# A change to a kernel

A Trainium2 kernel in raw Bass. Each change is traced through the code before it is run; then its result is given, and at the end why.

## The inputs

The reference program's inputs, by name, type and shape:

~~~text
x: float32 [6250, 256]
src: int32 [100000]
dst: int32 [100000]
edge_weight: float32 [100000]
L0_gnn_W: float32 [256, 256]
L1_gnn_W1: float32 [256, 128]
L1_gnn_b1: float32 [128]
L1_gnn_g1: float32 [128]
L1_gnn_be1: float32 [128]
L1_gnn_W2: float32 [128, 64]
L1_gnn_b2: float32 [64]
L1_gnn_g2: float32 [64]
L1_gnn_be2: float32 [64]
L1_gnn_Wfc: float32 [448, 256]
L1_gnn_bfc: float32 [256]
L2_gnn_eps: float32 [1]
L2_gnn_w1: float32 [256, 256]
L2_gnn_b1: float32 [256]
L2_gnn_w2: float32 [256, 256]
L2_gnn_b2: float32 [256]
L3_gnn_W: float32 [256, 256]
L3_gnn_b: float32 [256]
L3_gnn_gamma: float32 [256]
L3_gnn_beta: float32 [256]
~~~

## The kernel

This version passes the check below.

~~~python
import concourse.bass as bass
from concourse import mybir
F32 = mybir.dt.float32
BF16 = mybir.dt.bfloat16
I32 = mybir.dt.int32
ALU = mybir.AluOpType
ACT = mybir.ActivationFunctionType
AX = mybir.AxisListType
ET = mybir.EngineType
N = 6250
E = 100000
D = 256
NT = 49
NC = 782
CG = 4
NG = 196
W = 128
AW = 6400
LAST = 6272
RING = 4
EARLY = 6
SRING = 3
AR = N + 128
EPS = 1e-5
ZR0 = 14
ZR = ZR0 + RING * CG
LOADREGS = 14
def rows(t):
    return min(128, N - 128 * t)
def cols(t):
    return slice(128 * t, 128 * t + rows(t))
def chunks(g):
    return min(CG, NC - CG * g)
def copy_of(c):
    return c % 2 if c < EARLY * CG else c % CG
def taken(k, g):
    return sum(copy_of(c) == k for c in range(min(NC, CG * g + CG)))
class Count:
    def __init__(self, nc, name):
        self.sem = nc.alloc_semaphore(name)
        self.n = 0
        self.at = {}
    def on(self, instruction, k=1):
        instruction.then_inc(self.sem, k)
        self.n += k
        return self.n
    def mark(self, t, instruction, k=1):
        self.at[t] = self.on(instruction, k)
    def of(self, engine, t):
        self.by(engine, self.at[t])
    def by(self, engine, value=None):
        value = self.n if value is None else value
        if value > 0:
            engine.wait_ge(self.sem, value)
def build(nc, a, out):
    v, sc, pe, pool, sp = nc.vector, nc.scalar, nc.tensor, nc.gpsimd, nc.sync
    def sb(name, shape, dt=F32):
        return nc.alloc_sbuf_tensor(name, shape, dt)
    def count(name):
        return Count(nc, name)
    accT = sb("accT", [128, 2, AW])
    xT = sb("xT", [128, 2, N])
    degB = sb("degB", [128, AW])
    rows_buf = sb("rows_buf", [128, ZR, D])
    Z = rows_buf[:, 0:ZR0, :]
    G = rows_buf[:, ZR0:ZR, :].rearrange("p (r c) d -> p r c d", c=CG)
    S = sb("S", [128, SRING, CG, W])
    idx = sb("idx", [128, NC], I32)
    early = xT[:, :, :].rearrange("p h n -> p (h n)")
    part = [early[:, 784 * i:784 * i + 784] for i in range(6)]
    tgt = part[0].bitcast(I32)
    srcf, spare, cnt = (q.rearrange("p (g c) -> p g c", c=CG) for q in part[1:4])
    srcA = part[5].rearrange("p (g c) -> p g c", c=CG)
    srch = part[4].bitcast(BF16)[:, 0:784]
    Su = early[:, 4800:5312].bitcast(BF16).rearrange("p (r j w) -> p r j w", r=2, j=CG)
    lower = early[:, 5376:5504]
    identb = early[:, 5504:5568].bitcast(BF16)
    srcl = part[4].bitcast(BF16)[:, 784:1568]
    pidx = sb("pidx", [128, 1])
    wgt = sb("wgt", [128, NG * CG])
    dst0 = sb("dst0", [128, NG, CG])
    cur = sb("cur", [128, NG, CG])
    base0 = sb("base0", [1, NG], I32)
    base = sb("base", [1, NG], I32)
    rnd = sb("rnd", [1, 2], I32)
    XR = sb("XR", [128, 4, D])
    XS = sb("XS", [128, 4, D])
    stat = [sb(f"stat{i}", [128, ZR, 6]) for i in range(2)]
    mv = [sb(f"mv{i}", [128, ZR, 2]) for i in range(2)]
    rstd = [sb(f"rstd{i}", [128, ZR]) for i in range(2)]
    nmr = [sb(f"nmr{i}", [128, ZR]) for i in range(2)]
    bst = sb("bst", [128, 25, 6])
    bmv = sb("bmv", [128, 2])
    bsc = sb("bsc", [128, 4])
    dnm = sb("dnm", [128, NT])
    iota = sb("iota", [128, W])
    ident = sb("ident", [128, 128])
    ones = sb("ones", [1, 128])
    onesb = sb("onesb", [128, 128], BF16)
    epsc = sb("epsc", [128, 1])
    e1 = sb("e1", [128, 1])
    W0 = sb("W0", [128, 2, D])
    W1 = sb("W1", [128, 2, 128])
    W2 = sb("W2", [128, 64])
    Wf = sb("Wf", [128, 3, D])
    Wf3 = sb("Wf3", [64, D])
    M1 = sb("M1", [128, 2, D])
    M2 = sb("M2", [128, 2, D])
    W3 = sb("W3", [128, 2, D])
    vec1 = sb("vec1", [128, 3])
    vec2 = sb("vec2", [64, 3])
    mb1 = sb("mb1", [128, 2])
    rowb = sb("rowb", [128, 2, D])
    l3 = sb("l3", [128, 3, D])
    PS = [nc.alloc_psum_tensor(f"PS{i}", [128, 512], F32) for i in range(8)]
    X1 = nc.dram_tensor("X1", [N, D], F32, kind="Internal").ap()
    X2 = nc.dram_tensor("X2", [N, D], F32, kind="Internal").ap()
    X3 = nc.dram_tensor("X3", [N, D], F32, kind="Internal").ap()
    T1 = nc.dram_tensor("T1", [N, 128], F32, kind="Internal").ap()
    T2 = nc.dram_tensor("T2", [N, 64], F32, kind="Internal").ap()
    T3 = nc.dram_tensor("T3", [N, D], F32, kind="Internal").ap()
    A = nc.dram_tensor("A", [CG * AR, D], F32, kind="Internal").ap()
    s_edge, s_w = count("s_edge"), count("s_w")
    dsti = S[:, 0:2, :, :].bitcast(I32).rearrange("p a b c -> p (a b c)")[:, 0:NG * CG]
    s_edge.on(sp.dma_start(dsti, a["dst"]), 16)
    s_edge.on(sp.dma_start(idx[:, :], a["src"]), 16)
    s_edge.on(sp.dma_start(wgt[:, :], a["edge_weight"]), 16)
    s_zero = [count(f"s_zero{k}") for k in range(CG)]
    halves = lambda ap: ap.rearrange("(k p) n -> p k n", p=128)
    for dst, src in [
        (W0[:, :, :], halves(a["L0_gnn_W"])), (W1[:, :, :], halves(a["L1_gnn_W1"])), (W2[:, :], a["L1_gnn_W2"]),
        (Wf[:, :, :], halves(a["L1_gnn_Wfc"][0:384, :])), (Wf3[:, :], a["L1_gnn_Wfc"][384:448, :]),
        (M1[:, :, :], halves(a["L2_gnn_w1"])), (M2[:, :, :], halves(a["L2_gnn_w2"])), (W3[:, :, :], halves(a["L3_gnn_W"])),
        (vec1[:, :], a["vec1"]), (vec2[:, :], a["vec2"]), (mb1[:, :], a["L2_gnn_b1"]),
        (rowb[:, 0, :], a["L1_gnn_bfc"]), (rowb[:, 1, :], a["L2_gnn_b2"]), (e1[:, :], a["L2_gnn_eps"]),
        (l3[:, 0, :], a["L3_gnn_b"]), (l3[:, 1, :], a["L3_gnn_gamma"]), (l3[:, 2, :], a["L3_gnn_beta"]),
    ]:
        s_w.on(sp.dma_start(dst, src), 16)
    s_cst, s_d = count("s_cst"), count("s_d")
    def link(ins):
        s_d.on(ins)
        s_d.by(v)
    iti = S[:, 2, 0, :].bitcast(I32)
    s_io = count("s_io")
    s_io.on(pool.iota(iti, pattern=[[1, W]], base=0, channel_multiplier=0))
    pi32 = S[:, 2, 1, 0:1].bitcast(I32)
    s_io.on(pool.iota(pi32, pattern=[[0, 1]], base=0, channel_multiplier=1))
    s_io.on(pool.memset(accT[:, :, :], 0.0))
    s_io.on(pool.memset(lower[:, :], 1.0))
    s_io.on(pool.memset(ident[:, :], 0.0))
    s_io.by(pool)
    s_cst.on(pool.affine_select(out=ident[:, :], in_=ident[:, :], compare_op=ALU.not_equal, fill=1.0, base=0,
                                pattern=[[-1, 128]], channel_multiplier=1))
    s_cst.on(pool.affine_select(out=lower[:, :], in_=lower[:, :], compare_op=ALU.is_gt, fill=0.0, base=0,
                                pattern=[[-1, 128]], channel_multiplier=1))
    s_cst.by(pool)
    pool.tensor_copy(identb[:, :], ident[:, :])
    pool.memset(ones[:, :], 1.0)
    pool.memset(onesb[:, :], 1.0)
    pool.memset(epsc[:, :], EPS)
    s_cst.on(pool.memset(degB[:, :], 1.0))
    zeros = accT[:, :, :].rearrange("p h n -> p (h n)")
    s_io.by(sp)
    for k in range(CG):
        s_zero[k].on(sp.dma_start(A[AR * k:AR * k + 6272, :].rearrange("(p r) d -> p (r d)", p=128), zeros[:, 0:49 * D]), 16)
        s_zero[k].on(sp.dma_start(A[AR * k + 6272:AR * k + AR, :], zeros[0:AR - 6272, 0:D]), 16)
    s_mn, s_par, s_rnd = count("s_mn"), count("s_par"), count("s_rnd")
    red = Z.rearrange("p a b -> p (a b)")
    mnB, mxB, mnN, mxN = (red[:, 256 * i:256 * i + NG] for i in range(4))
    big = red[:, 1024:1024 + NG * CG].rearrange("p (g c) -> p g c", c=CG)
    s_edge.by(v)
    link(v.tensor_copy(dst0[:, :, :], dsti.rearrange("p (g c) -> p g c", c=CG)))
    link(v.tensor_scalar(big, dst0[:, :, :], 0.0, 1.0e6, ALU.is_lt, ALU.mult))
    link(v.tensor_tensor(big, big, dst0[:, :, :], ALU.add))
    link(v.tensor_reduce(mnN, big, AX.X, ALU.min))
    link(v.tensor_scalar(mnN, mnN, -1.0, None, ALU.mult))
    s_mn.on(v.tensor_reduce(mxN, dst0[:, :, :], AX.X, ALU.max))
    s_mn.by(pool)
    RMAX = bass.bass_isa.ReduceOp.max
    s_par.on(pool.partition_all_reduce(mnB, mnN, 128, RMAX))
    s_par.on(pool.partition_all_reduce(mxB, mxN, 128, RMAX))
    s_par.by(v)
    link(v.tensor_scalar(mnB, mnB, -1.0, None, ALU.mult))
    link(v.tensor_tensor(dst0[:, :, :], dst0[:, :, :], mnB.unsqueeze(2).broadcast_to([128, NG, CG]), ALU.subtract))
    link(v.tensor_scalar(base0[:, :], mnB[0:1, :], float(LAST), None, ALU.min))
    link(v.tensor_tensor(mxN, mxB, mnB, ALU.subtract))
    link(v.tensor_reduce(rnd[:, 0:1], mxN[0:1, :], AX.X, ALU.max))
    link(v.tensor_scalar(rnd[:, 1:2], rnd[:, 0:1], 7, None, ALU.logical_shift_right))
    link(v.tensor_scalar(rnd[:, 0:1], rnd[:, 1:2], 1.0, None, ALU.add))
    s_io.by(v)
    link(v.tensor_copy(iota[:, :], iti))
    link(v.tensor_copy(pidx[:, :], pi32))
    tmpi = red[:, 2048:2048 + NC].bitcast(I32)
    link(v.memset(srcf[:, :, :], 0.0))
    link(v.memset(cnt[:, :, :], 0.0))
    srcv = srcf[:, :, :].rearrange("p g c -> p (g c)")[:, 0:NC]
    link(v.tensor_copy(srcv, idx[:, :]))
    link(v.tensor_scalar(tmpi, idx[:, :], 63, None, ALU.bitwise_and))
    link(v.tensor_copy(srcl[:, 0:NC], tmpi))
    link(v.tensor_tensor(tmpi, idx[:, :], tmpi, ALU.subtract))
    link(v.tensor_copy(srch[:, 0:NC], tmpi))
    link(v.tensor_scalar(pidx[:, :], pidx[:, :], float(N), None, ALU.add))
    link(v.tensor_copy(srcA[:, :, :], srcf[:, :, :]))
    for c in range(NG * CG):
        if copy_of(c) and (c < EARLY * CG):
            v.tensor_scalar(srcA[:, c // CG, c % CG:c % CG + 1], srcf[:, c // CG, c % CG:c % CG + 1], float(AR * copy_of(c)), None, ALU.add)
    for j in range(1, CG):
        v.tensor_scalar(srcA[:, EARLY:NG, j:j + 1], srcf[:, EARLY:NG, j:j + 1], float(AR * j), None, ALU.add)
    s_rnd.on(v.tensor_scalar(spare[:, :, :], srcf[:, :, :], -1.0, pidx[:, 0:1], ALU.mult, ALU.add))
    LOOP = [ET.Pool, ET.PE, ET.DVE]
    LOOP0 = LOOP + [ET.Activation, ET.SP]
    for e in (pool, pe, v, sc, sp):
        s_rnd.by(e)
        s_cst.by(e)
        s_w.by(e)
        s_d.by(e)
    R = nc.values_load(rnd[0:1, 0:1], engines=LOOP0, min_val=1, max_val=1 << 20,
                       skip_runtime_bounds_check_because="worked out from the edges")
    s_g = [nc.alloc_semaphore(f"s_g{i}") for i in range(RING)]
    s_S = nc.alloc_semaphore("s_S")
    s_pe = nc.alloc_semaphore("s_pe")
    s_acc = nc.alloc_semaphore("s_acc")
    s_endp = nc.alloc_semaphore("s_endp")
    s_ende = nc.alloc_semaphore("s_ende")
    s_gop = nc.alloc_semaphore("s_gop")
    s_goe = nc.alloc_semaphore("s_goe")
    s_agg = count("s_agg")
    def aggregate(table, width, acc, weighted):
        H = max(1, width // 128)
        F = min(128, width)
        link(v.tensor_copy(cur[:, :, :], dst0[:, :, :]))
        link(v.tensor_copy(base[:, :], base0[:, :]))
        with nc.Fori(0, R, engines=LOOP):
            for g in range(NG):
                k = chunks(g)
                if g >= RING:
                    pool.wait_ge(s_pe, g - RING + 1)
                for j in range(k):
                    c = CG * g + j
                    pool.indirect_dma_start(G[:, g % RING, j, 0:width], None, table,
                                            bass.IndirectOffsetOnAxis(idx[:, c:c + 1], 0)).then_inc(s_g[g % RING], 16)
                pe.wait_ge(s_S, g + 1)
                if g >= 2:
                    pe.wait_ge(s_acc, g - 1)
                arrived = sum(16 * chunks(q) for q in range(g % RING, g + 1, RING))
                pe.wait_ge(s_g[g % RING], arrived)
                for h in range(H):
                    for j in range(k):
                        last = pe.matmul(PS[g % 2][0:F, W * h:W * h + W], G[:, g % RING, j, F * h:F * h + F],
                                         S[:, g % SRING, j, :], start=j == 0, stop=j == k - 1)
                last.then_inc(s_pe, 1)
            def onehot(g):
                if g >= SRING:
                    v.wait_ge(s_pe, g - SRING + 1)
                for j in range(chunks(g)):
                    c = CG * g + j
                    if weighted:
                        last = v.tensor_scalar(S[:, g % SRING, j, :], iota[:, :], cur[:, g, j:j + 1], wgt[:, c:c + 1],
                                               ALU.is_equal, ALU.mult)
                    else:
                        last = v.tensor_scalar(S[:, g % SRING, j, :], iota[:, :], cur[:, g, j:j + 1], None, ALU.is_equal)
                last.then_inc(s_S, 1)
            onehot(0)
            for g in range(NG):
                if g % LOADREGS == 0:
                    los = nc.values_load_multi_w_load_instructions(
                        base[0:1, g:g + LOADREGS], engines=[ET.DVE], min_val=0, max_val=LAST,
                        skip_runtime_bounds_check_because="held under LAST")[1]
                if g + 1 < NG:
                    onehot(g + 1)
                v.wait_ge(s_pe, g + 1)
                if g:
                    v.wait_ge(s_acc, g)
                lo = los[g % LOADREGS]
                aw = acc(lo)
                got = PS[g % 2][0:F, 0:W * H]
                if H > 1:
                    got = got.rearrange("p (h w) -> p h w", h=H)
                v.tensor_tensor(aw, got, aw, ALU.add).then_inc(s_acc, 1)
            for i in range(RING):
                pool.wait_ge(s_g[i], sum(16 * chunks(q) for q in range(i, NG, RING)))
            pool.sem_inc(s_endp, 1)
            pe.sem_inc(s_ende, 1)
            v.wait_ge(s_acc, NG)
            v.wait_ge(s_endp, 1)
            v.wait_ge(s_ende, 1)
            for s in [s_S, s_pe, s_acc, s_endp, s_ende]:
                v.sem_clear(s)
            v.tensor_scalar(cur[:, :, :], cur[:, :, :], float(W), None, ALU.subtract).then_inc(s_acc, 1)
            v.tensor_scalar(base[:, :], base[:, :], float(W), float(LAST), ALU.add, ALU.min).then_inc(s_acc, 1)
            v.wait_ge(s_acc, 2)
            v.sem_clear(s_acc)
            v.sem_inc(s_gop, 1)
            pool.wait_ge(s_gop, 1)
            pool.sem_clear(s_gop)
            pool.dma_reset(range(s_g[0].num, s_g[0].num + RING))
            for s in s_g:
                pool.sem_clear(s)
            pool.sem_inc(s_goe, 1)
            pe.wait_ge(s_goe, 1)
            pe.sem_clear(s_goe)
        v.sem_inc(s_agg.sem, 1)
        s_agg.n += 1
    wide = lambda lo: accT[:, :, bass.ds(lo, W)]
    def names(*ns):
        return [count("s_" + n) for n in ns]
    s_ld = [count(f"s_ld{i}") for i in range(4)]
    s_st = [count(f"s_st{i}") for i in range(ZR)]
    s_ts = [count(f"s_ts{i}") for i in range(4)]
    s_al = [count(f"s_al{i}") for i in range(RING)]
    s_mm, s_z, s_nm, s_tp, s_tc, s_xs = names("mm", "z", "nm", "tp", "tc", "xs")
    s_bs, s_ag, s_sq, s_rc, s_nr = ([count(f"s_{n}{i}") for i in range(2)] for n in ("bs", "ag", "sq", "rc", "nr"))
    s_a1, s_a2, s_ta, s_ca, s_h, s_hs, s_hb, s_hc, s_dt, s_q, s_pb = names(
        "a1", "a2", "ta", "ca", "h", "hs", "hb", "hc", "dt", "q", "pb")
    s_bm, s_bb, s_bq, s_ba, s_rl, s_u, s_uc, s_e, s_n1, s_ga, s_be = names(
        "bm", "bb", "bq", "ba", "rl", "u", "uc", "e", "n1", "ga", "be")
    def pipeline(stages):
        stages = sorted(stages, key=lambda x: -x[0])
        for step in range(NT + stages[0][0]):
            for lag, f in stages:
                if 0 <= step - lag < NT:
                    f(step - lag)
    def zs(ring, t):
        return rows_buf[0:rows(t), t % ring, :]
    def residual(src):
        def load(t):
            if t >= 4:
                s_z.of(sp, t - 4)
            s_ld[t % 4].mark(t, sp.dma_start(XR[0:rows(t), t % 4, :], src[cols(t), :]), 16)
        return load
    def multiply(products, ready):
        def f(t):
            ready(t)
            if t >= 2:
                s_z.of(pe, t - 2)
            ops = products(t)
            for i, (l, r) in enumerate(ops):
                ins = pe.matmul(PS[2 + t % 2][0:rows(t), 0:D], l, r, start=i == 0, stop=i == len(ops) - 1)
            s_mm.mark(t, ins)
        return f
    def normalise(lag, ring, w, given, done):
        def bn(t):
            given.of(v, t)
            s_bs[w].mark(t, v.bn_stats(stat[w][0:rows(t), t % ring, :], zs(ring, t)))
        def ag(t):
            s_bs[w].of(v, t)
            s_ag[w].mark(t, v.bn_aggr(mv[w][0:rows(t), t % ring, :], stat[w][0:rows(t), t % ring, :]))
        def root(t):
            k, r = t % ring, rows(t)
            s_ag[w].of(sc, t)
            s_sq[w].mark(t, sc.activation(rstd[w][0:r, k:k + 1], mv[w][0:r, k, 1:2], ACT.Sqrt, bias=epsc[0:r, 0:1]))
        def rec(t):
            k, r = t % ring, rows(t)
            s_sq[w].of(v, t)
            s_rc[w].mark(t, v.reciprocal(rstd[w][0:r, k:k + 1], rstd[w][0:r, k:k + 1]))
        def neg(t):
            k, r = t % ring, rows(t)
            s_rc[w].of(v, t)
            s_nr[w].mark(t, v.scalar_tensor_tensor(nmr[w][0:r, k:k + 1], mv[w][0:r, k, 0:1], -1.0, rstd[w][0:r, k:k + 1],
                                                   ALU.mult, ALU.mult))
        def norm(t):
            k, r = t % ring, rows(t)
            s_nr[w].of(sc, t)
            done.mark(t, sc.activation(zs(ring, t), zs(ring, t), ACT.Identity, scale=rstd[w][0:r, k:k + 1],
                                       bias=nmr[w][0:r, k:k + 1]))
        return [(lag + i, f) for i, f in enumerate((bn, ag, root, rec, neg, norm))]
    def free(ring, t):
        if t >= ring:
            s_st[t % ring].of(v, t - ring)
    def store(ring, dst):
        def f(t):
            s_nm.of(sp, t)
            s_st[t % ring].mark(t, sp.dma_start(dst[cols(t), :], zs(ring, t)), 16)
        return f
    def transpose(src, given):
        def f(t):
            given.of(pe, t)
            if t >= 2:
                s_tc.of(pe, t - 2)
            x, r = src(t), rows(t)
            for h in range(2):
                ins = pe.transpose(PS[4 + t % 2][:, 128 * h:128 * h + r], x[:, 128 * h:128 * h + 128], ident[0:r, 0:r])
            s_tp.mark(t, ins)
        return f
    def turned(dst, scale=1.0):
        def f(t):
            s_tp.of(sc, t)
            p = PS[4 + t % 2][:, 0:256].rearrange("p (h w) -> p h w", h=2)[:, :, 0:rows(t)]
            s_tc.mark(t, sc.activation(dst[:, :, cols(t)], p, ACT.Identity, scale=scale))
        return f
    def stored(engine):
        for s in s_st + s_ts:
            s.by(engine)
    def table_rows(lag, table, width, lhs, rhs, ready):
        def mm(t):
            ready(t)
            if t >= 2:
                s_hs.of(pe, t - 2)
            for i in range(len(rhs)):
                ins = pe.matmul(PS[6 + t % 2][0:rows(t), 0:width], lhs(i, t), rhs[i], start=i == 0, stop=i == len(rhs) - 1)
            s_h.mark(t, ins)
        def scale(t):
            r = rows(t)
            s_h.of(sc, t)
            if t >= 4:
                s_ts[t % 4].of(sc, t - 4)
            s_hs.mark(t, sc.activation(XS[0:r, t % 4, 0:width], PS[6 + t % 2][0:r, 0:width], ACT.Identity, scale=dnm[0:r, t:t + 1]))
        def put(t):
            s_hs.of(sp, t)
            s_ts[t % 4].mark(t, sp.dma_start(table[cols(t), :], XS[0:rows(t), t % 4, 0:width]), 16)
        return [(lag, mm), (lag + 1, scale), (lag + 2, put)]
    def first_sums(width, lhs, rhs, init):
        for b in range(13):
            lo, n = 512 * b, min(512, N - 512 * b)
            if b >= 2:
                s_hc.of(pe, b - 2)
            for i in range(len(lhs)):
                ins = pe.matmul(PS[b % 2][0:width, 0:n], lhs[i], rhs(i, lo, n), start=i == 0, stop=i == len(lhs) - 1)
            s_hb.mark(b, ins)
            s_hb.of(v, b)
            s_hc.mark(b, v.tensor_tensor(init[:, lo:lo + n], PS[b % 2][0:width, 0:n], degB[0:width, lo:lo + n], ALU.mult))
        s_hc.by(v)
    def batch_norm(x, F, vec):
        B = 500
        nb = (N + B - 1) // B
        def stats(b):
            s_bb.of(v, b)
            for i in range(2 * b, min(2 * b + 2, 25)):
                ins = v.bn_stats(bst[0:F, i, :], x[:, 250 * i:250 * i + 250])
            s_bq.mark(b, ins)
        s_agg.by(sc)
        for b in range(nb):
            lo, n = B * b, min(B, N - B * b)
            s_bm.mark(b, v.tensor_tensor(x[:, lo:lo + n], x[:, lo:lo + n], degB[0:F, lo:lo + n], ALU.mult))
            s_bm.of(sc, b)
            s_bb.mark(b, sc.activation(x[:, lo:lo + n], x[:, lo:lo + n], ACT.Identity, bias=vec[:, 0:1]))
            if b >= 2:
                stats(b - 2)
        stats(nb - 2)
        stats(nb - 1)
        s_bq.by(v)
        s_ba.on(v.bn_aggr(bmv[0:F, :], bst[0:F, :, :]))
        s_ba.by(sc)
        s_q.on(sc.activation(bsc[0:F, 0:1], bmv[0:F, 1:2], ACT.Sqrt, bias=epsc[0:F, 0:1]))
        s_q.by(v)
        link(v.reciprocal(bsc[0:F, 1:2], bsc[0:F, 0:1]))
        link(v.tensor_tensor(bsc[0:F, 2:3], bsc[0:F, 1:2], vec[:, 1:2], ALU.mult))
        link(v.scalar_tensor_tensor(bsc[0:F, 3:4], bmv[0:F, 0:1], -1.0, bsc[0:F, 2:3], ALU.mult, ALU.mult))
        link(v.tensor_tensor(bsc[0:F, 3:4], bsc[0:F, 3:4], vec[:, 2:3], ALU.add))
        s_d.by(sc)
    def rectify(x, F):
        def f(t):
            if t % 4 == 0:
                lo, n = 128 * t, min(512, N - 128 * t)
                s_rl.mark(t // 4, sc.activation(x[:, lo:lo + n], x[:, lo:lo + n], ACT.Relu, scale=bsc[0:F, 2:3], bias=bsc[0:F, 3:4]))
        return f
    x1T = accT[:, 0, 0:N]
    x2T = accT[0:64, 1, 0:N]
    def spread():
        link(v.tensor_copy(cur[:, :, :], dst0[:, :, :]))
        link(v.tensor_copy(base[:, :], base0[:, :]))
        s_d.by(sp)
        last2 = lambda g: (chunks(g) + 1) // 2
        pairs = lambda g: 2 * g
        with nc.Fori(0, R, engines=LOOP0):
            def load_x(g):
                if g % LOADREGS == 0:
                    spread.los = nc.values_load_multi_w_load_instructions(
                        base[0:1, g:g + LOADREGS], engines=[ET.SP], min_val=0, max_val=LAST,
                        skip_runtime_bounds_check_because="held under LAST")[1]
                if g >= 4:
                    sp.wait_ge(s_Y, 2 * (g - 3))
                sp.dma_start(XR[:, g % 4, :], a["xpad"][bass.ds(spread.los[g % LOADREGS], 128), :]).then_inc(s_x[g % 4], 16)
            def source_rows(g):
                if g >= 2:
                    pe.wait_ge(s_b, g - 1)
                for j in range(chunks(g)):
                    c = CG * g + j
                    o = PS[g % 2][:, 128 * j:128 * j + 128]
                    pe.matmul(o, srch[:, c:c + 1].broadcast_to([128, 128]), identb[:, :], start=True, stop=False)
                    last = pe.matmul(o, srcl[:, c:c + 1].broadcast_to([128, 128]), identb[:, :], start=False, stop=True)
                last.then_inc(s_sr, 1)
            def prepare(g):
                k = chunks(g)
                if g >= 2:
                    v.wait_ge(s_M, g - 1)
                for j in range(k):
                    c = CG * g + j
                    v.tensor_scalar(Su[:, g % 2, j, :], iota[:, :], cur[:, g, j:j + 1], None, ALU.is_equal)
                    v.tensor_scalar(S[:, g % 2, j, :], iota[:, :], cur[:, g, j:j + 1], wgt[:, c:c + 1],
                                    ALU.is_equal, ALU.mult)
                v.wait_ge(s_sr, g + 1)
                v.tensor_tensor(Eq[:, g % 2, 0:k, :], PS[g % 2][:, 0:128 * k].rearrange("p (j e) -> p j e", j=k),
                                srcf[:, g, 0:k].unsqueeze(2).broadcast_to([128, k, 128]), ALU.is_equal).then_inc(s_eq, 1)
                v.wait_ge(s_eq, g + 1)
                for j in range(k):
                    last = v.tensor_tensor_reduce(out=junk[:, j, :], in0=Eq[:, g % 2, j, :], in1=lower[:, :], scale=1.0, scalar=0.0,
                                                  op0=ALU.mult, op1=ALU.add, accum_out=cnt[:, g, j:j + 1])
                last.then_inc(s_cn, 1)
                v.wait_ge(s_cn, 2 * g + 1)
                v.scalar_tensor_tensor(cnt[:, g, 0:k], cnt[:, g, 0:k], 0.0, spare[:, g, 0:k], ALU.is_gt, ALU.mult).then_inc(s_cn, 1)
                v.wait_ge(s_cn, 2 * g + 2)
                v.tensor_tensor(tgt[:, CG * g:CG * g + k], cnt[:, g, 0:k], srcA[:, g, 0:k], ALU.add).then_inc(s_b, 1)
            def routes(g):
                k = chunks(g)
                pe.wait_ge(s_b, g + 1)
                if g >= 2:
                    pe.wait_ge(s_da, g - 1)
                for j in range(k):
                    pe.matmul(PS[6 + g % 2][:, 0:W], onesb[:, :], Su[:, g % 2, j, :], start=j == 0, stop=j == k - 1)
                if g >= 2:
                    pe.wait_ge(s_mc, g - 1)
                for j in range(k):
                    last = pe.matmul(PS[2 + g % 2][:, 128 * j:128 * j + 128], S[:, g % 2, j, :], Eq[:, g % 2, j, :],
                                     start=True, stop=True)
                last.then_inc(s_M, 1)
            def routes_out(g):
                k = chunks(g)
                sc.wait_ge(s_M, g + 1)
                if g >= 2:
                    sc.wait_ge(s_Y, 2 * (g - 1))
                sc.activation(Ms[:, g % 2, 0:128 * k], PS[2 + g % 2][:, 0:128 * k], ACT.Identity).then_inc(s_mc, 1)
            def messages(g):
                pe.wait_ge(s_mc, g + 1)
                pe.wait_ge(s_x[g % 4], 16 * (g // 4 + 1))
                for q in range(2):
                    n = 2 * g + q
                    if n >= 2:
                        pe.wait_ge(s_yc, n - 1)
                    js = [j for j in (2 * q, 2 * q + 1) if j < chunks(g)]
                    for j in js:
                        last = pe.matmul(PS[4 + n % 2][:, D * (j % 2):D * (j % 2) + D], Ms[:, g % 2, 128 * j:128 * j + 128],
                                         XR[:, g % 4, :], start=True, stop=True)
                    if js:
                        last.then_inc(s_Y, 1)
            def messages_out(g):
                if g >= RING:
                    for j in range(CG):
                        if taken(j, g - RING):
                            sc.wait_ge(s_k[j], 16 * taken(j, g - RING))
                for q in range(2):
                    n = 2 * g + q
                    js = [j for j in (2 * q, 2 * q + 1) if j < chunks(g)]
                    if js:
                        sc.wait_ge(s_Y, n + 1)
                        sc.activation(G[:, g % RING, js[0]:js[-1] + 1, :],
                                      PS[4 + n % 2][:, 0:D * len(js)].rearrange("p (j d) -> p j d", j=len(js)),
                                      ACT.Identity).then_inc(s_yc, 1)
            for g in range(NG):
                load_x(g)
            source_rows(0)
            for g in range(NG + 1):
                if g + 1 < NG:
                    source_rows(g + 1)
                if g < NG:
                    routes(g)
                    routes_out(g)
                if g >= 1:
                    messages(g - 1)
                    messages_out(g - 1)
            uses = [0] * CG
            for g in range(NG):
                pool.wait_ge(s_b, g + 1)
                for j in range(chunks(g)):
                    c = CG * g + j
                    if j % 2 == 0:
                        pool.wait_ge(s_yc, 2 * g + j // 2 + 1)
                    n = copy_of(c)
                    if uses[n]:
                        pool.wait_ge(s_k[n], 16 * uses[n])
                    else:
                        s_zero[n].by(pool)
                    uses[n] += 1
                    pool.indirect_dma_start(A, bass.IndirectOffsetOnAxis(tgt[:, c:c + 1], 0), G[:, g % RING, j, :], None,
                                            compute_op=ALU.add).then_inc(s_k[n], 16)
            prepare(0)
            for g in range(NG):
                if g % LOADREGS == 0:
                    los = nc.values_load_multi_w_load_instructions(
                        base[0:1, g:g + LOADREGS], engines=[ET.DVE], min_val=0, max_val=LAST,
                        skip_runtime_bounds_check_because="held under LAST")[1]
                if g + 1 < NG:
                    prepare(g + 1)
                v.wait_ge(s_M, g + 1)
                if g:
                    v.wait_ge(s_da, g)
                dw = degB[:, bass.ds(los[g % LOADREGS], W)]
                v.tensor_tensor(dw, PS[6 + g % 2][:, 0:W], dw, ALU.add).then_inc(s_da, 1)
            for j in range(CG):
                pool.wait_ge(s_k[j], 16 * taken(j, NG - 1))
            for e, s in ((pool, s_end[0]), (pe, s_end[1]), (sc, s_end[2]), (sp, s_end[3])):
                e.sem_inc(s, 1)
                v.wait_ge(s, 1)
            v.wait_ge(s_da, NG)
            for s in s_x + s_end + [s_sr, s_b, s_eq, s_cn, s_M, s_mc, s_Y, s_yc, s_da]:
                v.sem_clear(s)
            v.tensor_scalar(cur[:, :, :], cur[:, :, :], float(W), None, ALU.subtract).then_inc(s_da, 1)
            v.tensor_scalar(base[:, :], base[:, :], float(W), float(LAST), ALU.add, ALU.min).then_inc(s_da, 1)
            v.wait_ge(s_da, 2)
            v.sem_clear(s_da)
            for i, e in ((0, pool), (1, pe), (3, sp)):
                v.sem_inc(s_go[i], 1)
                e.wait_ge(s_go[i], 1)
                e.sem_clear(s_go[i])
            pool.dma_reset(range(s_k[0].num, s_k[0].num + CG))
            for s in s_k:
                pool.sem_clear(s)
            pool.sem_inc(s_go[2], 1)
            sc.wait_ge(s_go[2], 1)
            sc.sem_clear(s_go[2])
        v.sem_inc(s_agg.sem, 1)
        s_agg.n += 1
        pool.sem_inc(s_spread.sem, 1)
        s_spread.n += 1
    s_x = [nc.alloc_semaphore(f"s_x{i}") for i in range(4)]
    s_k = [nc.alloc_semaphore(f"s_k{i}") for i in range(CG)]
    s_end = [nc.alloc_semaphore(f"s_end{i}") for i in range(4)]
    s_go = [nc.alloc_semaphore(f"s_go{i}") for i in range(4)]
    s_sr, s_b, s_eq, s_cn, s_M, s_mc, s_Y, s_yc, s_da = (
        nc.alloc_semaphore(n) for n in ("s_sr", "s_b", "s_eq", "s_cn", "s_M", "s_mc", "s_Y", "s_yc", "s_da"))
    s_spread = count("s_spread")
    Eq = Z[:, 0:4, :].rearrange("p a b -> p (a b)").rearrange("p (r j e) -> p r j e", r=2, j=CG)
    Ms = Z[:, 4:8, :].rearrange("p a b -> p (a b)").rearrange("p (r n) -> p r n", r=2)
    junk = Z[:, 8:10, :].rearrange("p a b -> p (a b)").rearrange("p (j e) -> p j e", j=CG)
    spread()
    s_agg.by(sc)
    s_spread.by(sp)
    s_agg.by(pe)
    s_agg.by(v)
    link(v.memset(dnm[:, :], 0.0))
    s_d.by(sc)
    s_dq, s_dr, s_nq = names("dq", "dr", "nq")
    def load_sums(t):
        r, slot = rows(t), t % RING
        if t >= RING:
            s_ta.of(sp, t - RING)
        s_al[slot].mark(t, sp.dma_start(G[0:r, slot, :, :], A.rearrange("(k n) d -> n k d", k=CG)[cols(t), :, :]), 16)
    def add_pairs(t):
        r, slot = rows(t), t % RING
        s_al[slot].of(pool, t)
        s_a1.mark(t, pool.tensor_tensor(G[0:r, slot, 0:2, :], G[0:r, slot, 0:2, :], G[0:r, slot, 2:4, :], ALU.add))
    def add_last(t):
        r, slot = rows(t), t % RING
        s_a1.of(v, t)
        s_a2.mark(t, v.tensor_tensor(G[0:r, slot, 0, :], G[0:r, slot, 0, :], G[0:r, slot, 1, :], ALU.add))
    def turn_sums(t):
        r, slot = rows(t), t % RING
        s_a2.of(pe, t)
        if t >= 2:
            s_ca.of(pe, t - 2)
        for h in range(2):
            pe.transpose(PS[t % 2][:, 128 * h:128 * h + r], G[0:r, slot, 0, 128 * h:128 * h + 128], ident[0:r, 0:r])
        s_ta.mark(t, pe.matmul(PS[t % 2][0:r, 256:257], degB[0:1, cols(t)], ones[0:1, 0:1], start=True, stop=True))
    def sums_out(t):
        s_ta.of(sc, t)
        p = PS[t % 2][:, 0:256].rearrange("p (h w) -> p h w", h=2)[:, :, 0:rows(t)]
        s_nq.mark(t, sc.activation(dnm[0:rows(t), t:t + 1], PS[t % 2][0:rows(t), 256:257], ACT.Sqrt))
        s_ca.mark(t, sc.activation(accT[:, :, cols(t)], p, ACT.Identity))
    def degree_roots(t):
        s_ta.of(sc, t)
        s_dq.mark(t, sc.activation(degB[:, cols(t)], degB[:, cols(t)], ACT.Sqrt))
    def degree_inverses(t):
        s_nq.of(v, t)
        v.reciprocal(dnm[0:rows(t), t:t + 1], dnm[0:rows(t), t:t + 1])
        s_dq.of(v, t)
        s_dr.mark(t, v.reciprocal(degB[:, cols(t)], degB[:, cols(t)]))
    def add_residual(ring):
        def f(t):
            free(ring, t)
            s_ld[t % 4].of(v, t)
            s_mm.of(v, t)
            s_z.mark(t, v.tensor_tensor(zs(ring, t), PS[2 + t % 2][0:rows(t), 0:D], XR[0:rows(t), t % 4, :], ALU.add))
        return f
    pipeline([(0, load_sums), (2, add_pairs), (3, add_last), (4, turn_sums), (5, sums_out), (5, degree_roots), (6, degree_inverses), (4, residual(a["xpad"])),
              (6, multiply(lambda t: [(accT[:, h, cols(t)], W0[:, h, :]) for h in range(2)], lambda t: s_ca.of(pe, t))),
              (7, add_residual(ZR0))]
             + normalise(8, ZR0, 0, s_z, s_nm)
             + [(14, store(ZR0, X1)), (14, transpose(lambda t: zs(ZR0, t), s_nm)), (15, turned(xT))]
             + table_rows(16, T1, 128, lambda i, t: xT[:, i, cols(t)], [W1[:, 0, :], W1[:, 1, :]], lambda t: (s_tc.of(pe, t), s_dr.of(sc, t))))
    s_dr.by(sc)
    for s in s_ts:
        s.by(pool)
    s_ta.by(pool)
    s_mm.by(v)
    s_ca.by(pe)
    first_sums(128, [W1[:, 0, :], W1[:, 1, :]], lambda i, lo, n: xT[:, i, lo:lo + n], x1T)
    aggregate(T1, 128, lambda lo: accT[:, 0, bass.ds(lo, W)], False)
    batch_norm(x1T, 128, vec1)
    pipeline([(0, rectify(x1T, 128))]
             + table_rows(1, T2, 64, lambda i, t: accT[:, 0, cols(t)], [W2[:, :]], lambda t: s_rl.of(pe, t // 4)))
    for s in s_ts:
        s.by(pool)
    first_sums(64, [W2[:, :]], lambda i, lo, n: accT[:, 0, lo:lo + n], x2T)
    aggregate(T2, 64, lambda lo: accT[0:64, 1, bass.ds(lo, W)], False)
    stored(sp)
    batch_norm(x2T, 64, vec2)
    s_e.on(v.tensor_scalar(e1[:, :], e1[:, :], 1.0, None, ALU.add))
    s_e.by(sc)
    s_e.by(pe)
    def add_bias(t):
        free(ZR, t)
        s_mm.of(v, t)
        s_pb.mark(t, v.tensor_tensor(zs(ZR, t), PS[2 + t % 2][0:rows(t), 0:D], rowb[0:rows(t), 0, :], ALU.add))
    def relu_residual(t):
        s_pb.of(v, t)
        s_ld[t % 4].of(v, t)
        s_z.mark(t, v.scalar_tensor_tensor(zs(ZR, t), zs(ZR, t), 0.0, XR[0:rows(t), t % 4, :], ALU.max, ALU.add))
    def cat(t):
        return [(xT[:, 0, cols(t)], Wf[:, 0, :]), (xT[:, 1, cols(t)], Wf[:, 1, :]), (accT[:, 0, cols(t)], Wf[:, 2, :]),
                (accT[0:64, 1, cols(t)], Wf3[:, :])]
    pipeline([(0, rectify(x2T, 64)), (0, residual(X1)), (1, multiply(cat, lambda t: s_rl.of(pe, t // 4))), (2, add_bias),
              (3, relu_residual)]
             + normalise(4, ZR, 0, s_z, s_nm)
             + [(10, store(ZR, X2)), (10, transpose(lambda t: zs(ZR, t), s_nm)), (11, turned(accT, e1[:, 0:1]))])
    stored(pool)
    s_tp.by(pool)
    s_tc.by(v)
    aggregate(X2, D, wide, True)
    stored(sp)
    s_agg.by(pe)
    def hidden(t):
        if t % 4:
            return
        lo, n = 128 * t, min(512, N - 128 * t)
        for o in range(2):
            i = t // 2 + o
            if i >= 2:
                s_uc.of(pe, i - 2)
            for h in range(2):
                ins = pe.matmul(PS[i % 2][:, 0:n], M1[:, h, 128 * o:128 * o + 128], accT[:, h, lo:lo + n], start=h == 0, stop=h == 1)
            s_u.mark(i, ins)
    def hidden_out(t):
        if t % 4:
            return
        lo, n = 128 * t, min(512, N - 128 * t)
        for o in range(2):
            i = t // 2 + o
            s_u.of(sc, i)
            s_uc.mark(i, sc.activation(xT[:, o, lo:lo + n], PS[i % 2][:, 0:n], ACT.Relu, bias=mb1[:, o:o + 1]))
    def bias_residual(t):
        r = rows(t)
        s_ld[t % 4].of(pool, t)
        s_pb.mark(t, pool.tensor_tensor(XR[0:r, t % 4, :], XR[0:r, t % 4, :], rowb[0:r, 1, :], ALU.add))
    def add_biased(t):
        free(ZR, t)
        s_pb.of(v, t)
        s_mm.of(v, t)
        s_z.mark(t, v.tensor_tensor(zs(ZR, t), PS[2 + t % 2][0:rows(t), 0:D], XR[0:rows(t), t % 4, :], ALU.add))
    def by_degree(t):
        r = rows(t)
        s_nm.of(v, t)
        if t >= 4:
            s_ts[t % 4].of(v, t - 4)
            s_tp.of(v, t - 4)
        s_xs.mark(t, v.tensor_scalar(XS[0:r, t % 4, :], zs(ZR, t), dnm[0:r, t:t + 1], None, ALU.mult))
    def put_table(t):
        s_xs.of(sp, t)
        s_ts[t % 4].mark(t, sp.dma_start(T3[cols(t), :], XS[0:rows(t), t % 4, :]), 16)
    pipeline([(0, hidden), (1, hidden_out), (1, residual(X2)), (3, bias_residual),
              (4, multiply(lambda t: [(xT[:, h, cols(t)], M2[:, h, :]) for h in range(2)], lambda t: s_uc.of(pe, 2 * (t // 4) + 1))),
              (5, add_biased)]
             + normalise(6, ZR, 0, s_z, s_nm)
             + [(12, store(ZR, X3)), (12, by_degree), (13, put_table), (13, transpose(lambda t: XS[0:rows(t), t % 4, :], s_xs)),
                (14, turned(accT))])
    stored(pool)
    s_xs.by(pool)
    s_tc.by(v)
    aggregate(T3, D, wide, False)
    stored(sp)
    s_agg.by(pe)
    def convolved(t):
        r = rows(t)
        free(ZR, t)
        s_mm.of(v, t)
        s_a1.mark(t, v.scalar_tensor_tensor(zs(ZR, t), PS[2 + t % 2][0:r, 0:D], dnm[0:r, t:t + 1], l3[0:r, 0, :], ALU.mult, ALU.add))
    def gamma(t):
        s_n1.of(pool, t)
        s_ga.mark(t, pool.tensor_tensor(zs(ZR, t), zs(ZR, t), l3[0:rows(t), 1, :], ALU.mult))
    def beta(t):
        s_ga.of(pool, t)
        s_be.mark(t, pool.tensor_tensor(zs(ZR, t), zs(ZR, t), l3[0:rows(t), 2, :], ALU.add))
    def relu_residual3(t):
        s_be.of(v, t)
        s_ld[t % 4].of(v, t)
        s_z.mark(t, v.scalar_tensor_tensor(zs(ZR, t), zs(ZR, t), 0.0, XR[0:rows(t), t % 4, :], ALU.max, ALU.add))
    def multiply3(t):
        if t >= 2:
            s_a1.of(pe, t - 2)
        for h in range(2):
            ins = pe.matmul(PS[2 + t % 2][0:rows(t), 0:D], accT[:, h, cols(t)], W3[:, h, :], start=h == 0, stop=h == 1)
        s_mm.mark(t, ins)
    pipeline([(0, multiply3), (1, convolved)] + normalise(2, ZR, 1, s_a1, s_n1)
             + [(9, gamma), (10, beta), (8, residual(X3)), (11, relu_residual3)]
             + normalise(12, ZR, 0, s_z, s_nm) + [(18, store(ZR, out))])
    stored(sp)
_GIVEN = ["xpad", "src", "dst", "edge_weight", "L0_gnn_W", "L1_gnn_W1", "L1_gnn_W2", "L1_gnn_Wfc", "L1_gnn_bfc", "L2_gnn_eps",
          "L2_gnn_w1", "L2_gnn_b1", "L2_gnn_w2", "L2_gnn_b2", "L3_gnn_W", "L3_gnn_b", "L3_gnn_gamma", "L3_gnn_beta",
          "vec1", "vec2"]
def kernel(**inputs):
    import numpy as np
    import concourse.bacc as bacc
    from concourse.bass_utils import run_bass_kernel_spmd
    given = {k: np.asarray(v) for k, v in inputs.items()}
    def by_chunk(x, n, fill):
        full = np.full(128 * n, fill, x.dtype)
        full[:E] = x
        return full.reshape(n, 128).T
    given["src"] = by_chunk(given["src"], NC, 0)
    given["dst"] = by_chunk(given["dst"], NG * CG, -1)
    given["edge_weight"] = by_chunk(given["edge_weight"], NG * CG, 0)
    given["L0_gnn_W"] = given["L0_gnn_W"].T
    given["xpad"] = np.concatenate([given["x"], np.zeros((AW - N, D), given["x"].dtype)])
    given["L3_gnn_W"] = given["L3_gnn_W"].T
    for k in ("L3_gnn_b", "L3_gnn_gamma", "L3_gnn_beta", "L1_gnn_bfc", "L2_gnn_b2"):
        given[k] = np.broadcast_to(given[k], (128, D))
    given["L2_gnn_eps"] = np.broadcast_to(given["L2_gnn_eps"].reshape(1, 1), (128, 1))
    given["L2_gnn_b1"] = given["L2_gnn_b1"].reshape(2, 128).T
    given["vec1"] = np.stack([given["L1_gnn_b1"], given["L1_gnn_g1"], given["L1_gnn_be1"]], axis=1)
    given["vec2"] = np.stack([given["L1_gnn_b2"], given["L1_gnn_g2"], given["L1_gnn_be2"]], axis=1)
    nc = bacc.Bacc("TRN2", target_bir_lowering=False, num_devices=1)
    arrays, args = {}, {}
    for name in _GIVEN:
        x = np.ascontiguousarray(given[name])
        arrays[f"in_{name}"] = x
        args[name] = nc.dram_tensor(f"in_{name}", x.shape, mybir.dt.from_np(x.dtype), kind="ExternalInput").ap()
    out = nc.dram_tensor("out_y", (N, D), F32, kind="ExternalOutput").ap()
    build(nc, args, out)
    r = run_bass_kernel_spmd(nc, [arrays], core_ids=[0])
    return r.results[0]["out_y"]
~~~

## The check

Each version is built for the chip and then run in the instruction-level simulator with its race detector on. The run must end, and the outputs must be finite and agree with the reference within bounds. A version can fail by a data race, a semaphore race, a deadlock, NaN or inf, wrong values, a read of memory that it has not written, or a refusal by the build. The simulator fills memory that was never written with NaN and refuses most reads of bytes that still belong to an earlier tile.

## Change 1, to the kernel above

~~~diff
--- before.py
+++ after.py
@@ -18,7 +18,7 @@
 AW = 6400
 LAST = 6272
 RING = 4
-EARLY = 6
+EARLY = 8
 SRING = 3
 AR = N + 128
 EPS = 1e-5
@@ -126,6 +126,16 @@
     s_edge.on(sp.dma_start(idx[:, :], a["src"]), 16)
     s_edge.on(sp.dma_start(wgt[:, :], a["edge_weight"]), 16)
     s_zero = [count(f"s_zero{k}") for k in range(CG)]
+    s_zr = count("s_zr")
+    zeros = accT[:, 0, 0:7 * D].rearrange("p (q d) -> p q d", d=D)
+    s_zr.on(v.memset(zeros, 0.0))
+    def clear(e, k):
+        s_zr.by(e)
+        to = A[AR * k:AR * k + 6272, :].rearrange("(p r q) d -> p r q d", p=128, r=7)
+        s_zero[k].on(e.dma_start(to, zeros.unsqueeze(1).broadcast_to([128, 7, 7, D])), 16)
+        s_zero[k].on(e.dma_start(A[AR * k + 6272:AR * k + AR, :], zeros[0:AR - 6272, 0, :]), 16)
+    clear(sp, 0)
+    clear(sp, 1)
     halves = lambda ap: ap.rearrange("(k p) n -> p k n", p=128)
     for dst, src in [
         (W0[:, :, :], halves(a["L0_gnn_W"])), (W1[:, :, :], halves(a["L1_gnn_W1"])), (W2[:, :], a["L1_gnn_W2"]),
@@ -145,7 +155,8 @@
     s_io.on(pool.iota(iti, pattern=[[1, W]], base=0, channel_multiplier=0))
     pi32 = S[:, 2, 1, 0:1].bitcast(I32)
     s_io.on(pool.iota(pi32, pattern=[[0, 1]], base=0, channel_multiplier=1))
-    s_io.on(pool.memset(accT[:, :, :], 0.0))
+    s_io.on(pool.memset(accT[:, 0, 7 * D:AW], 0.0))
+    s_io.on(pool.memset(accT[:, 1, :], 0.0))
     s_io.on(pool.memset(lower[:, :], 1.0))
     s_io.on(pool.memset(ident[:, :], 0.0))
     s_io.by(pool)
@@ -159,11 +170,6 @@
     pool.memset(onesb[:, :], 1.0)
     pool.memset(epsc[:, :], EPS)
     s_cst.on(pool.memset(degB[:, :], 1.0))
-    zeros = accT[:, :, :].rearrange("p h n -> p (h n)")
-    s_io.by(sp)
-    for k in range(CG):
-        s_zero[k].on(sp.dma_start(A[AR * k:AR * k + 6272, :].rearrange("(p r) d -> p (r d)", p=128), zeros[:, 0:49 * D]), 16)
-        s_zero[k].on(sp.dma_start(A[AR * k + 6272:AR * k + AR, :], zeros[0:AR - 6272, 0:D]), 16)
     s_mn, s_par, s_rnd = count("s_mn"), count("s_par"), count("s_rnd")
     red = Z.rearrange("p a b -> p (a b)")
     mnB, mxB, mnN, mxN = (red[:, 256 * i:256 * i + NG] for i in range(4))
@@ -462,6 +468,10 @@
         s_d.by(sp)
         last2 = lambda g: (chunks(g) + 1) // 2
         pairs = lambda g: 2 * g
+        for i in range(4):
+            sc.wait_ge(s_x[i], 16)
+        clear(sc, 2)
+        clear(sc, 3)
         with nc.Fori(0, R, engines=LOOP0):
             def load_x(g):
                 if g % LOADREGS == 0:
~~~

### Trace

1. The hunks in order.
 - `EARLY = 8`: alters `copy_of`, `taken`, the `srcA` offsets and `uses` in `spread`.
 - A new block adds semaphore `s_zr`, a Vector memset of `accT[:, 0, 0:1792]`, the helper `clear`, and two calls on sp for copies 0 and 1 of `A`.
 - The pool memset of `accT` is split into `accT[:, 0, 1792:6400]` and `accT[:, 1, :]`.
 - The old zeroing on sp goes, with its `s_io.by(sp)`.
 - In `spread`, before `nc.Fori`, sc waits for each `s_x[i] >= 16`, then clears copies 2 and 3.

2. Is `accT` still wholly initialised? Half 0: Vector writes 0..1791 and pool 1792..6399. Half 1: pool writes 0..6399. The three ranges share no byte, so two engines writing without an order between them do no harm. Columns 6250..6399, which windows with `lo` up to 6272 later read and add to, are in the pool part and stay zero.

3. Shapes in `clear`. `zeros` is [128, 7, 256]; `unsqueeze(1)` gives [128, 1, 7, 256], broadcast to [128, 7, 7, 256]. The destination has 6272 rows = 128 * 7 * 7, so `(p r q) d` with r=7 gives q=7 and the same shape. Per partition the destination is 49 rows * 256 = 12544 contiguous elements, and each is named once. The source has a zero step of count 7 in a free dimension. The Trainium skill's DMA page allows a source to repeat and forbids only repeated destinations. Dim 0 steps one partition, later dims stay in the row. A run is at most 1792 * 4 = 7168 bytes, so descriptor counts (on the order of 128*7/16 = 56 per engine if runs stay whole, and still only 392 per engine by single `A` rows) are far under 65,535.
 The tail: AR = 6378, 6378 - 6272 = 106 rows against `zeros[0:106, 0, :]` = [106, 256]. For k=3 the end is 4*6378, exactly the size of `A`. Both shapes agree.

4. Who orders the read of `zeros`? `s_zr.on(v.memset(...))` makes the count 1, and `clear` begins with `s_zr.by(e)`, a `wait_ge` of 1 on the issuing engine. The memset is the first Vector instruction and waits for nothing, so sp cannot be stuck there. sc passes the same wait before copies 2 and 3. Vector and sc may both take part legally: an SBUF memset on Vector, and a plain fp32 DMA on the Activation queue.

5. The wait `s_io.by(sp)` is gone. What else did it cover on sp? The later sp work in `spread` loads `XR` and reads `base`. Before `values_load`, sp takes `s_rnd`, `s_cst`, `s_w` and `s_d`; `s_cst` is incremented by pool after `s_io.by(pool)`, so sp is ordered behind those pool writes anyway. The weight loads touch buffers that pool never writes. Nothing lost.

6. Could sc hang on `s_x`? Inside the loop `load_x(g)` for g = 0..3 skips `s_Y` and issues loads to `s_x[0..3]`, each giving 16. Their inputs are `base`, covered by `s_d.by(sp)`, and `a["xpad"]`. They need nothing from sc. At g=4 sp waits `s_Y >= 2`, which needs `messages(0)`, which needs `s_mc >= 1` from `routes_out(0)` on sc, which follows the four new waits. So sc waits only on things already issuable.
 That holds if entering `nc.Fori` does not join all engines. The body of `Fori` is not printed; the kernel hand-builds its end-of-round handshake with `s_end` and `s_go` over all engines, which would be pointless were each trip joined. The evidence on the page favours no join.

7. Can a different increment meet the new wait? `s_x[0]` goes to 32 only through `load_x(4)`, shown to lie after sc has passed. At the wait it climbs from 0 to 16 through one DMA, and the full 16 is required. What of the clear? `v.sem_clear(s)` for `s_x` follows `v.wait_ge(s_end[2], 1)`, and `sc.sem_inc(s_end[2], 1)` follows the new waits in sc's program order. With R = 2 or more sc does not repeat the wait, since it is outside the loop. No semaphore race.

8. Who waits for the zeroing of copies 2 and 3? On pool, `uses[n]` is 0 at first use and `s_zero[n].by(pool)` is emitted. The Python count at that line is 32 for all four, since `clear(sc, 2)` and `clear(sc, 3)` were traced before the loop body. Both DMAs share one semaphore, but 32 is the full sum, so intermediate counts cannot pass. A second trip sees 32 still standing; nobody clears `s_zero`.
 Pool order: c=0 takes copy 0, c=1 copy 1. For c<32 only 0 and 1. c=34 is the first on copy 2, c=35 on copy 3. Pool blocks there until sc's DMAs land, already issued without dependence on pool. No cycle.

9. Offsets under `EARLY = 8`. For c=31, `copy_of` is 1 and the first loop adds 6378. For c=32, group 8, j=0: copy 0, nothing. The second loop covers `EARLY:NG` = 8..195 for j=1..3. Group 8 j=2 gets 2*6378, matching `copy_of(34)=2`. The two loops write disjoint columns. Redirected duplicates land on N+p+6378*copy, at most 6377 within the copy. Good.
 The final Vector op `s_rnd.on` completes after them as in the loop's old form; the prior ops write `srcA`, read by Vector in `prepare`, which Vector reaches only behind its own wait on `s_rnd`. Only two odd groups' worth of extra tiny instructions (c = 25,27,29,31) are added.

10. Reuse of `G` slots. At g=4 sc waits for `taken(0,0)=2` and `taken(1,0)=2`, i.e. 32 on each; copies 2 and 3 give 0 and are skipped, right since group 0 used none. At g=11, `taken(0,7)=16`, `taken(1,7)=16`. At g=12, `taken(0..3, 8)` = 17, 17, 1, 1: the waits are 272, 272, 16, 16. Pool has serialised each copy: its k-th use waits `16*uses`. At the last, pool waits `16 * taken(j, 195)`, total 782 over copies, equal to `uses`. Consistent.

11. When is `zeros` overwritten? First by `sums_out` on sc, after `s_agg.by(sc)`. That increment follows Vector's `s_end[0]` wait, after pool, which passed all four `s_zero` waits of 32. All reads of `accT` by the zero DMAs have finished. `load_sums` on sp reads `A` after `s_spread.by(sp)`, likewise behind pool.
 `dma_reset` covers only the `s_k` numbers, at a point where sc's DMAs are complete.

12. Resources: one more semaphore, on about 133, under the 256 on the core, of which some are reserved. No SBUF growth. `zeros` and `clear` are not rebound before `spread()` is called, and `s_x` is allocated before that call.

13. Weighing: no fault was met. The riskiest new access is the Activation-queue zeroing of copies 2 and 3 while the loop is running, closed by `s_zero[n].by(pool)` at 32. The remaining doubt is the new sc wait on a semaphore raised within the loop, should loop entry join engines. The forecast is a pass.

Verdict before the run: it passes the check (chance of passing: 86 in 100).

### Result

The version passed the check.

## Why change 1 passed

A near version failed with a data race:

~~~text
RaceCondition: Single-core race (core 0)
WRITE(rows_buf) without proper synchronization with prior op READ(rows_buf) that updates s_zero2 to 16, but this WRITE only waited on s_zero2 >= 0. The prior op is SDMA packets on HWDGE queue of Activation (qActDynamicHW) engines 0,1,2,3,4,5,6,7,8,9,10,11,12,13,14,15 (#0 on engine 0).
Prior Instruction I-202 : ACT DMACopy wait:S[s_zr]>=1 out=[dt.float32@A_set+3265536:[[1792, 896], [1, 1], [1, 1792]]] in=[dt.float32@rows_buf_set+3328:[[7680, 128], [0, 7], [1, 1792]]] queue=qActDynamicHW mode=Copy oob_is_err=True cce_op=AluOpType.bypass single_packet=False ant_dge_precooked=False  update:S[s_zero2]+=16
[cut]
~~~

From that version to this one:

~~~diff
--- before.py
+++ after.py
@@ -128,5 +128,5 @@
     s_zero = [count(f"s_zero{k}") for k in range(CG)]
     s_zr = count("s_zr")
-    zeros = rows_buf[:, ZR0 - 1:ZR0 + 6, :]
+    zeros = accT[:, 0, 0:7 * D].rearrange("p (q d) -> p q d", d=D)
     s_zr.on(v.memset(zeros, 0.0))
     def clear(e, k):
@@ -156,5 +156,6 @@
     pi32 = S[:, 2, 1, 0:1].bitcast(I32)
     s_io.on(pool.iota(pi32, pattern=[[0, 1]], base=0, channel_multiplier=1))
-    s_io.on(pool.memset(accT[:, :, :], 0.0))
+    s_io.on(pool.memset(accT[:, 0, 7 * D:AW], 0.0))
+    s_io.on(pool.memset(accT[:, 1, :], 0.0))
     s_io.on(pool.memset(lower[:, :], 1.0))
     s_io.on(pool.memset(ident[:, :], 0.0))
~~~

The riskiest point is the source of the zeroing that sc starts just before the loop in `spread`. `clear(sc, 2)` and `clear(sc, 3)` only issue DMAs, and sc then goes on to `messages_out`. Only pool waits for them, at `s_zero[n].by(pool)` on the first use of copies 2 and 3 (c=34 and c=35).

The near version took `zeros` from `rows_buf[:, ZR0 - 1:ZR0 + 6, :]`, rows 13 to 19. Rows 14 to 19 are `G` slot 0 and half of slot 1. The message names I-202, an ACT DMACopy reading `rows_buf_set+3328` (13 * 256), and a write that waited on `s_zero2 >= 0`. The writer is cut off; likely it is the `sc.activation(G[:, g % RING, ...` of `messages_out`, which for g below RING has no `s_k` wait and never has an `s_zero` wait.

Here `zeros` is `accT[:, 0, 0:7 * D]`, which nothing in `spread` writes. Its next writer, `sums_out`, comes after `s_agg.by(sc)`. That increment follows Vector's wait on `s_end[0]`, which pool raises after its `s_zero` waits. The split pool memset starts at column `7 * D`, so it stays off the source already being read.

The deciding rule, that an engine may overwrite a DMA's source only once it is ordered behind that DMA's completion, is shown by the message and agrees with the Trainium skill's DMA page.

On a chip. No chip run of this version is shown, and a pass in the simulator leaves that open.

The trace in hindsight. The forecast was right. Step 11 decided it: it asked when `zeros` is next overwritten and followed `sums_out` back through `s_agg`, `s_end[0]` and pool's `s_zero` waits. Step 2 closed the split memset with disjoint ranges. Recounted: 896 runs give 56 per engine, `taken(0..3, 8)` is 17, 17, 1, 1, and both clears of a copy sum to 32.

Step 13 ranks the readiness of copies 2 and 3 first; the near run shows that reuse of the source is the sharper risk. Step 6 rested on the body of `Fori`, which is left out, and inferred from the hand-built handshake that loop entry joins no engines. The pass settles that the sc wait on `s_x` does not hang in the simulator.

To carry over. When a DMA is moved so that it runs beside a loop, find the next writer of its source as well as the readers of its destination, and check that each is behind the DMA's completion semaphore.
